# Moving the second-to-last tile's top layers behind the last tile's Gram products, with new buffers for the tail, and earlier transposes during tile 0

A Trainium2 kernel in raw Bass, reviewed for correctness before it was run.

## The reference

~~~python
import numpy as np
import jax
import jax.numpy as jnp
def _softmax(x, axis=-1):
    return jax.nn.softmax(x, axis=axis)
def _gelu(x):
    return jax.nn.gelu(x, approximate=True)
def _silu(x):
    return jax.nn.silu(x)
def _sigmoid(x):
    return jax.nn.sigmoid(x)
def _layernorm(x, axis=-1, eps=1e-05):
    m = jnp.mean(x, axis=axis, keepdims=True)
    v = jnp.var(x, axis=axis, keepdims=True)
    return (x - m) / jnp.sqrt(v + eps)
def _scatter_add(tgt, idx, src, axis=0):
    return tgt.at[idx].add(src)
def _segment_sum(src, seg, n):
    return jax.ops.segment_sum(src, seg, n)
kernel_name = 'mk_dlrm_tower_d1_rec_r8_b9d384'
def setup_inputs(seed: int=0):
    np.random.seed(seed)
    _w = jnp.asarray
    def _rec_inputs():
        import jax
        import jax.numpy as jnp
        _tk = jax.random.key(seed)
        dense_ctx = jax.random.normal(jax.random.fold_in(_tk, 190), (2048, 16), jnp.float32)
        ids = jnp.stack([jax.random.randint(jax.random.fold_in(_tk, 200 + f), (2048,), 0, v, jnp.int32) for f, v in enumerate([1250, 12500, 1000, 1250, 1000, 1000, 1000, 1250, 1000, 1000, 1250, 1250, 12500, 12500, 1000, 12500, 12500, 1250, 1000, 12500, 1250, 12500, 12500, 1250, 1000, 1250, 1000, 1000, 1250, 1000, 1000, 1250])], axis=1)
        tbl_0 = 0.05 * jax.random.normal(jax.random.fold_in(_tk, 500 + 0), (1250, 256), jnp.float32)
        tbl_1 = 0.05 * jax.random.normal(jax.random.fold_in(_tk, 500 + 1), (12500, 256), jnp.float32)
        tbl_2 = 0.05 * jax.random.normal(jax.random.fold_in(_tk, 500 + 2), (1000, 256), jnp.float32)
        tbl_3 = 0.05 * jax.random.normal(jax.random.fold_in(_tk, 500 + 3), (1250, 256), jnp.float32)
        tbl_4 = 0.05 * jax.random.normal(jax.random.fold_in(_tk, 500 + 4), (1000, 256), jnp.float32)
        tbl_5 = 0.05 * jax.random.normal(jax.random.fold_in(_tk, 500 + 5), (1000, 256), jnp.float32)
        tbl_6 = 0.05 * jax.random.normal(jax.random.fold_in(_tk, 500 + 6), (1000, 256), jnp.float32)
        tbl_7 = 0.05 * jax.random.normal(jax.random.fold_in(_tk, 500 + 7), (1250, 256), jnp.float32)
        tbl_8 = 0.05 * jax.random.normal(jax.random.fold_in(_tk, 500 + 8), (1000, 256), jnp.float32)
        tbl_9 = 0.05 * jax.random.normal(jax.random.fold_in(_tk, 500 + 9), (1000, 256), jnp.float32)
        tbl_10 = 0.05 * jax.random.normal(jax.random.fold_in(_tk, 500 + 10), (1250, 256), jnp.float32)
        tbl_11 = 0.05 * jax.random.normal(jax.random.fold_in(_tk, 500 + 11), (1250, 256), jnp.float32)
        tbl_12 = 0.05 * jax.random.normal(jax.random.fold_in(_tk, 500 + 12), (12500, 256), jnp.float32)
        tbl_13 = 0.05 * jax.random.normal(jax.random.fold_in(_tk, 500 + 13), (12500, 256), jnp.float32)
        tbl_14 = 0.05 * jax.random.normal(jax.random.fold_in(_tk, 500 + 14), (1000, 256), jnp.float32)
        tbl_15 = 0.05 * jax.random.normal(jax.random.fold_in(_tk, 500 + 15), (12500, 256), jnp.float32)
        tbl_16 = 0.05 * jax.random.normal(jax.random.fold_in(_tk, 500 + 16), (12500, 256), jnp.float32)
        tbl_17 = 0.05 * jax.random.normal(jax.random.fold_in(_tk, 500 + 17), (1250, 256), jnp.float32)
        tbl_18 = 0.05 * jax.random.normal(jax.random.fold_in(_tk, 500 + 18), (1000, 256), jnp.float32)
        tbl_19 = 0.05 * jax.random.normal(jax.random.fold_in(_tk, 500 + 19), (12500, 256), jnp.float32)
        tbl_20 = 0.05 * jax.random.normal(jax.random.fold_in(_tk, 500 + 20), (1250, 256), jnp.float32)
        tbl_21 = 0.05 * jax.random.normal(jax.random.fold_in(_tk, 500 + 21), (12500, 256), jnp.float32)
        tbl_22 = 0.05 * jax.random.normal(jax.random.fold_in(_tk, 500 + 22), (12500, 256), jnp.float32)
        tbl_23 = 0.05 * jax.random.normal(jax.random.fold_in(_tk, 500 + 23), (1250, 256), jnp.float32)
        tbl_24 = 0.05 * jax.random.normal(jax.random.fold_in(_tk, 500 + 24), (1000, 256), jnp.float32)
        tbl_25 = 0.05 * jax.random.normal(jax.random.fold_in(_tk, 500 + 25), (1250, 256), jnp.float32)
        tbl_26 = 0.05 * jax.random.normal(jax.random.fold_in(_tk, 500 + 26), (1000, 256), jnp.float32)
        tbl_27 = 0.05 * jax.random.normal(jax.random.fold_in(_tk, 500 + 27), (1000, 256), jnp.float32)
        tbl_28 = 0.05 * jax.random.normal(jax.random.fold_in(_tk, 500 + 28), (1250, 256), jnp.float32)
        tbl_29 = 0.05 * jax.random.normal(jax.random.fold_in(_tk, 500 + 29), (1000, 256), jnp.float32)
        tbl_30 = 0.05 * jax.random.normal(jax.random.fold_in(_tk, 500 + 30), (1000, 256), jnp.float32)
        tbl_31 = 0.05 * jax.random.normal(jax.random.fold_in(_tk, 500 + 31), (1250, 256), jnp.float32)
        _rk = jax.random.fold_in(_tk, 7)
        W_top1 = 0.0441942 * jax.random.normal(jax.random.fold_in(_tk, 801), (512, 512), jnp.float32)
        W_top2 = 0.0441942 * jax.random.normal(jax.random.fold_in(_tk, 802), (512, 256), jnp.float32)
        W_top3 = 0.0625 * jax.random.normal(jax.random.fold_in(_tk, 803), (256, 1), jnp.float32)
        b_top1 = jnp.zeros((512,), jnp.float32)
        b_top2 = jnp.zeros((256,), jnp.float32)
        return (dense_ctx, ids, tbl_0, tbl_1, tbl_2, tbl_3, tbl_4, tbl_5, tbl_6, tbl_7, tbl_8, tbl_9, tbl_10, tbl_11, tbl_12, tbl_13, tbl_14, tbl_15, tbl_16, tbl_17, tbl_18, tbl_19, tbl_20, tbl_21, tbl_22, tbl_23, tbl_24, tbl_25, tbl_26, tbl_27, tbl_28, tbl_29, tbl_30, tbl_31, W_top1, b_top1, W_top2, b_top2, W_top3)
    dense_ctx, ids, tbl_0, tbl_1, tbl_2, tbl_3, tbl_4, tbl_5, tbl_6, tbl_7, tbl_8, tbl_9, tbl_10, tbl_11, tbl_12, tbl_13, tbl_14, tbl_15, tbl_16, tbl_17, tbl_18, tbl_19, tbl_20, tbl_21, tbl_22, tbl_23, tbl_24, tbl_25, tbl_26, tbl_27, tbl_28, tbl_29, tbl_30, tbl_31, W_top1, b_top1, W_top2, b_top2, W_top3 = _rec_inputs()
    def _L0_rec_setup():
        import jax, jax.numpy as jnp
        import numpy as np
        B, N, D = (1024, 32, 256)
        key = jax.random.key(seed)
        x = jax.random.normal(key, (B, N, D), dtype=jnp.float32)
        return {'x': x}
    _L0_rec_all = _L0_rec_setup()
    _L0_rec_in = {k: v for k, v in _L0_rec_all.items() if k in ()}
    del _L0_rec_all
    return {'dense_ctx': dense_ctx, 'ids': ids, 'tbl_0': tbl_0, 'tbl_1': tbl_1, 'tbl_2': tbl_2, 'tbl_3': tbl_3, 'tbl_4': tbl_4, 'tbl_5': tbl_5, 'tbl_6': tbl_6, 'tbl_7': tbl_7, 'tbl_8': tbl_8, 'tbl_9': tbl_9, 'tbl_10': tbl_10, 'tbl_11': tbl_11, 'tbl_12': tbl_12, 'tbl_13': tbl_13, 'tbl_14': tbl_14, 'tbl_15': tbl_15, 'tbl_16': tbl_16, 'tbl_17': tbl_17, 'tbl_18': tbl_18, 'tbl_19': tbl_19, 'tbl_20': tbl_20, 'tbl_21': tbl_21, 'tbl_22': tbl_22, 'tbl_23': tbl_23, 'tbl_24': tbl_24, 'tbl_25': tbl_25, 'tbl_26': tbl_26, 'tbl_27': tbl_27, 'tbl_28': tbl_28, 'tbl_29': tbl_29, 'tbl_30': tbl_30, 'tbl_31': tbl_31, 'W_top1': W_top1, 'b_top1': b_top1, 'W_top2': W_top2, 'b_top2': b_top2, 'W_top3': W_top3}
def reference(dense_ctx, ids, tbl_0, tbl_1, tbl_2, tbl_3, tbl_4, tbl_5, tbl_6, tbl_7, tbl_8, tbl_9, tbl_10, tbl_11, tbl_12, tbl_13, tbl_14, tbl_15, tbl_16, tbl_17, tbl_18, tbl_19, tbl_20, tbl_21, tbl_22, tbl_23, tbl_24, tbl_25, tbl_26, tbl_27, tbl_28, tbl_29, tbl_30, tbl_31, W_top1, b_top1, W_top2, b_top2, W_top3):
    import jax
    import jax.numpy as jnp
    def _L0_rec_ref(x):
        import jax, jax.numpy as jnp
        import numpy as np
        B, N, D = (1024, 32, 256)
        b, n, d = x.shape
        iu, ju = jnp.triu_indices(n, k=1)
        dots = jnp.einsum('bnd,bmd->bnm', x, x)
        return dots[:, iu, ju]
    e = jnp.stack([tbl_0[ids[:, 0]], tbl_1[ids[:, 1]], tbl_2[ids[:, 2]], tbl_3[ids[:, 3]], tbl_4[ids[:, 4]], tbl_5[ids[:, 5]], tbl_6[ids[:, 6]], tbl_7[ids[:, 7]], tbl_8[ids[:, 8]], tbl_9[ids[:, 9]], tbl_10[ids[:, 10]], tbl_11[ids[:, 11]], tbl_12[ids[:, 12]], tbl_13[ids[:, 13]], tbl_14[ids[:, 14]], tbl_15[ids[:, 15]], tbl_16[ids[:, 16]], tbl_17[ids[:, 17]], tbl_18[ids[:, 18]], tbl_19[ids[:, 19]], tbl_20[ids[:, 20]], tbl_21[ids[:, 21]], tbl_22[ids[:, 22]], tbl_23[ids[:, 23]], tbl_24[ids[:, 24]], tbl_25[ids[:, 25]], tbl_26[ids[:, 26]], tbl_27[ids[:, 27]], tbl_28[ids[:, 28]], tbl_29[ids[:, 29]], tbl_30[ids[:, 30]], tbl_31[ids[:, 31]]], axis=1)
    z = _L0_rec_ref(e)
    z = z.reshape(z.shape[0], -1)
    h = jnp.concatenate([z, dense_ctx], axis=1)
    h = jnp.maximum(h @ W_top1 + b_top1, 0.0)
    h = jnp.maximum(h @ W_top2 + b_top2, 0.0)
    y = h @ W_top3
    return y
_drawn_inputs = setup_inputs
def setup_inputs(seed=0):
    import zlib
    import numpy as np
    out = dict(_drawn_inputs(seed))
    spreads = {'b_top1': (0.0, 0.1), 'b_top2': (0.0, 0.1)}
    factors = {}
    for name, (base, spread) in spreads.items():
        noise = np.random.default_rng([zlib.crc32(name.encode()), seed]).standard_normal(out[name].shape)
        drawn = base * np.exp(spread * noise) if base else spread * noise
        out[name] = jnp.asarray(drawn.astype(out[name].dtype))
    for name, factor in factors.items():
        out[name] = (out[name] * factor).astype(out[name].dtype)
    return out
~~~

## The kernel before

This version passed the check below.

~~~python
from contextlib import ExitStack
import numpy as np
import concourse.bass as bass
import concourse.mybir as mybir
FIELDS = 32
D = 256
P = 128
BATCH = 2048
CONTEXT = 16
HALF = FIELDS // 2
PAIRS = FIELDS * (FIELDS - 1) // 2
CYCLIC = FIELDS * (HALF - 1)
HIDDEN1 = 512
HIDDEN2 = 256
SMALL_ROWS = 1000
EVEN_FIELDS = [2, 4, 5]
ODD_FIELDS = [6, 8, 9]
SMALL_FIELDS = EVEN_FIELDS + ODD_FIELDS
SMALL = len(SMALL_FIELDS)
SLOTS = SMALL_FIELDS + [f for f in range(FIELDS) if f not in SMALL_FIELDS]
TILES = BATCH // P
def pair_order():
    upper = np.zeros((FIELDS, FIELDS), np.int64)
    rows, cols = np.triu_indices(FIELDS, k=1)
    upper[rows, cols] = upper[cols, rows] = np.arange(PAIRS)
    upper = upper[np.ix_(SLOTS, SLOTS)]
    order = [upper[i, (i + k) % FIELDS] for i in range(FIELDS) for k in range(1, HALF)]
    order += [upper[i, i + HALF] for i in range(HALF)]
    order += list(range(PAIRS, PAIRS + CONTEXT))
    return np.array(order)
def dlrm_tower(nc, dense_ctx, ids, small_ids, tables, w1, b1, w2, b2, w3, out):
    fp32 = mybir.dt.float32
    fp32r = mybir.dt.float32r
    int32 = mybir.dt.int32
    ALU = mybir.AluOpType
    ACT = mybir.ActivationFunctionType
    CHUNKS = D // P
    QUADS = P // FIELDS
    GROUPS = P // QUADS
    FEATURES = PAIRS + CONTEXT
    COLS = FIELDS - 1
    KC = FEATURES // P
    M1 = HIDDEN1 // P
    ZROW = FIELDS + HALF
    SUB = 8
    SP = SMALL_ROWS // SUB
    SP_WIDE = SP // 16 * 16
    EVENS = len(EVEN_FIELDS)
    PAIRED = [list(range(f, min(f + 2, FIELDS))) for f in range(SMALL, FIELDS, 2)]
    ODD_PAIRED = [list(range(f, min(f + 2, SMALL))) for f in range(EVENS, SMALL, 2)]
    UNITS = [(0, unit) for unit in PAIRED + ODD_PAIRED]
    BEGIN = [0, len(UNITS)]
    for later in range(1, TILES):
        UNITS += [(later, unit) for unit in PAIRED]
        BEGIN.append(len(UNITS))
    PLACES = 9
    ACT_UNITS = [0, 2, 4, 6, 8, 10, 12]
    RING = 4
    LOOK_AFTER = [2, 5, 8, 11]
    SPLIT_AFTER = [0, 2, 5, 8]
    EARLY_AFTER = [3, 4, 5, 6]
    TURN_FEATURES_AFTER = 6
    PLACE_AFTER = 7
    LAST_LAYER1_AFTER = [7, 8, 9, 10]
    LAST_LAYER2_AFTER = 11
    PARTS = 8
    GPP = GROUPS // PARTS
    BANK_GROUPS = GROUPS // 2
    HALVES = 2
    WIDE = 2 * COLS
    LAST_BANKS = 4
    LAST_GROUPS = GROUPS // LAST_BANKS
    AT_ONCE = 2
    STEPS = SUB // AT_ONCE
    IDS_RING = 3
    OUTS = 4 * CHUNKS
    LOOKUPS, FIRST = [], {}
    for step in range(-1, TILES):
        FIRST[step] = len(LOOKUPS)
        n = step + 1
        if step == -1:
            LOOKUPS += [(f, 0, 2) for f in range(EVENS)] + [(EVENS, 1, 2)]
        elif n < TILES and n % 2 == 0:
            LOOKUPS += [(f, n, 2) for f in range(EVENS)]
        elif n < TILES:
            LOOKUPS += [(f, n, min(2, TILES - n)) for f in range(EVENS + (n == 1), SMALL)]
    FIRST[TILES] = len(LOOKUPS)
    PRODUCTS = CHUNKS * SUB * 2
    ctx = ExitStack()
    with ctx:
        def sbuf(name, shape, dt=fp32):
            return ctx.enter_context(nc.sbuf_tensor(name, shape, dt))
        def psum(name, shape):
            return ctx.enter_context(nc.psum_tensor(name, shape, fp32))
        def sem(name):
            return ctx.enter_context(nc.semaphore(name))
        row_ids = sbuf("row_ids", [P, TILES, FIELDS], int32)
        ids_across = sbuf("ids_across", [P, IDS_RING, 2 * P], int32)
        row_numbers = sbuf("row_numbers", [SP, SUB], int32)
        sub_row = sbuf("sub_row", [SP, SUB])
        one_hot = [sbuf(f"one_hot{i}", [SP, SUB, 2 * P], fp32r) for i in range(2)]
        with nc.sbuf_tensor("landed", [SP, SMALL, SUB, 2, D], fp32) as landed:
            pass
        small = sbuf("small", [SP, SMALL, SUB, 2, D], fp32r)
        rows = sbuf("rows", [P, PLACES, 2, D])
        turned = sbuf("turned", [P, CHUNKS, P, FIELDS])
        ahead = sbuf("ahead", [P, SMALL, CHUNKS, 2 * P])
        products = sbuf("products", [P, COLS * (ZROW + 1)])
        area = sbuf("area", [P, SUB * D])
        w1_sb = sbuf("w1_sb", [P, KC, HIDDEN1])
        w2_sb = sbuf("w2_sb", [P, M1, HIDDEN2])
        w3_sb = sbuf("w3_sb", [P, HIDDEN2])
        b1_sb = sbuf("b1_sb", [P, M1])
        b2_sb = sbuf("b2_sb", [P, HIDDEN2])
        ident = sbuf("ident", [P, P])
        y_sb = sbuf("y_sb", [P, TILES])
        quad_ps = psum("quad_ps", [P, LAST_BANKS, 512])
        gram_ps = quad_ps[:, 0:2, :]
        turn_ps = [psum(f"turn_ps{i}", [P, 512]) for i in range(RING - 2)] + [quad_ps[:, b, :] for b in (2, 3)]
        look_ps = psum("look_ps", [P, 512])
        top_ps = psum("top_ps", [P, KC * P])
        features = area[:, 0:FEATURES]
        features_t = area[:, FEATURES:2 * FEATURES].rearrange("p (k s) -> p k s", k=KC)
        hidden1 = area[:, 2 * FEATURES:3 * FEATURES].rearrange("p (m s) -> p m s", m=M1)
        last_h1 = [top_ps, look_ps, turn_ps[0], turn_ps[1]]
        last_h2 = turn_ps[2]
        spare_ps = turn_ps[0]
        weighted = area[:, 3 * FEATURES:3 * FEATURES + HIDDEN2]
        y_rows = area[0:TILES, 0:P]
        high_ps = [bank[0:SP, 0:AT_ONCE * D].rearrange("p (r d) -> p r d", r=AT_ONCE)
                   for bank in (gram_ps[:, 1, :], top_ps)]
        square = products[:, 0:COLS * ZROW].rearrange("p (i j) -> p i j", j=ZROW)
        diagonal = products[:, :].rearrange("p (i k) -> p i k", k=ZROW + 1)
        row_ids_in = [sem(f"row_ids_in{i}") for i in range(2)]
        ids_across_in = [sem(f"ids_across_in{i}") for i in range(IDS_RING)]
        dense_in = sem("dense_in")
        weights_in = sem("weights_in")
        table_in = [sem(f"table_in{i}") for i in range(SMALL)]
        gathered = [sem(f"gathered{i}") for i in range(PLACES)]
        row_numbers_ready = sem("row_numbers_ready")
        ident_zero = sem("ident_zero")
        ident_ready = sem("ident_ready")
        sub_row_ready = sem("sub_row_ready")
        high_copied = sem("high_copied")
        low_parts = sem("low_parts")
        high_ready = sem("high_ready")
        one_hot_made = sem("one_hot_made")
        looked_up = sem("looked_up")
        look_kept = sem("look_kept")
        act_placed = sem("act_placed")
        dve_placed = sem("dve_placed")
        turn_done = sem("turn_done")
        act_kept = sem("act_kept")
        dve_kept = sem("dve_kept")
        gram_done = sem("gram_done")
        last_gram_done = sem("last_gram_done")
        act_aligned = sem("act_aligned")
        dve_aligned = sem("dve_aligned")
        unfolded = sem("unfolded")
        last_wrapped = sem("last_wrapped")
        dve_picked = sem("dve_picked")
        wrapped = sem("wrapped")
        picked = sem("picked")
        ft_done = sem("ft_done")
        ft_kept = sem("ft_kept")
        h1_done = sem("h1_done")
        last_h1_done = sem("last_h1_done")
        h1_kept = sem("h1_kept")
        h2_done = sem("h2_done")
        h2_kept = sem("h2_kept")
        y_done = sem("y_done")
        y_turned = sem("y_turned")
        y_kept = sem("y_kept")
        y_out = sem("y_out")
        PICKS = 3
        LOADED = KC + 4
        def by_act(n):
            return n - BEGIN[UNITS[n][0]] in ACT_UNITS
        def n_act_kept(n):
            return sum(by_act(m) for m in range(n + 1))
        def n_dve_kept(n):
            return sum(not by_act(m) for m in range(n + 1))
        def n_gathered(n):
            return 16 * sum(len(UNITS[m][1]) for m in range(n % PLACES, n + 1, PLACES))
        def n_ids(n):
            return 16 * (n // IDS_RING + 1)
        block = ctx.enter_context(nc.Block())
        @block.sync
        def _(sp):
            def load_ids(n):
                f, t, tiles = LOOKUPS[n]
                if n >= IDS_RING:
                    sp.wait_ge(one_hot_made, n - IDS_RING + 1)
                sp.dma_start(ids_across[:, n % IDS_RING, 0:tiles * P],
                             small_ids[f, t * P:(t + tiles) * P].partition_broadcast(P),
                             ).then_inc(ids_across_in[n % IDS_RING], 16)
            def load_table(i):
                table = tables[i].rearrange("(p r) d -> p r d", r=SUB)
                sp.dma_start(landed[0:SP_WIDE, i, :, 1, :], table[0:SP_WIDE, :, :]).then_inc(table_in[i], 16)
                sp.dma_start(landed[SP_WIDE:SP, i, :, 1, :], table[SP_WIDE:SP, :, :]).then_inc(table_in[i], 16)
            def load_dense(t):
                if t > 0:
                    sp.wait_ge(ft_done, t)
                sp.dma_start(features[:, PAIRS:FEATURES], dense_ctx[t * P:(t + 1) * P, :]).then_inc(dense_in, 16)
            sp.dma_start(row_ids[:, 0, :], ids[:, 0, :]).then_inc(row_ids_in[0], 16)
            load_ids(0)
            load_table(0)
            load_ids(1)
            load_ids(2)
            load_table(1)
            sp.dma_start(row_ids[:, 1:TILES, :], ids[:, 1:TILES, :]).then_inc(row_ids_in[1], 16)
            load_ids(3)
            load_ids(4)
            for i in range(2, SMALL):
                load_table(i)
            load_dense(0)
            sp.dma_start(w2_sb[:, :, :], w2.rearrange("(k p) n -> p k n", p=P)).then_inc(weights_in, 16)
            sp.dma_start(w3_sb[:, :], w3.rearrange("n a -> (a n)").partition_broadcast(P)).then_inc(weights_in, 16)
            sp.dma_start(b1_sb[:, :], b1).then_inc(weights_in, 16)
            sp.dma_start(b2_sb[:, :], b2.partition_broadcast(P)).then_inc(weights_in, 16)
            for c in range(KC):
                sp.dma_start(w1_sb[:, c, :], w1[c * P:(c + 1) * P, :]).then_inc(weights_in, 16)
            load_ids(5)
            for t in range(TILES):
                if t + 2 in FIRST:
                    for n in range(FIRST[t + 1], FIRST[t + 2]):
                        load_ids(n)
                if t + 1 < TILES:
                    load_dense(t + 1)
            sp.wait_ge(y_kept, 1)
            sp.dma_start(out.rearrange("(t p) a -> t (p a)", p=P), y_rows).then_inc(y_out, 16)
            sp.wait_ge(y_out, 16)
        @block.gpsimd
        def _(pool):
            def gather(n):
                t, unit = UNITS[n]
                if n == 0 or n == BEGIN[1]:
                    pool.wait_ge(row_ids_in[t], 16)
                if n >= PLACES:
                    pool.wait_ge(turn_done, n - PLACES + 1)
                for j, f in enumerate(unit):
                    pool.indirect_dma_start(
                        out=rows[:, n % PLACES, j, :], out_offset=None, in_=tables[f],
                        in_offset=bass.IndirectOffsetOnAxis(ap=row_ids[:, t, f:f + 1], axis=0),
                    ).then_inc(gathered[n % PLACES], 16)
            pool.memset(ident[:, :], 0.0).then_inc(ident_zero, 1)
            pool.wait_ge(ident_zero, 1)
            pool.affine_select(out=ident[:, :], in_=ident[:, :], compare_op=ALU.not_equal, fill=1.0,
                               base=0, pattern=[[-1, P]], channel_multiplier=1).then_inc(ident_ready, 1)
            pool.iota(row_numbers[:, :], pattern=[[1, SUB]], base=0,
                      channel_multiplier=SUB).then_inc(row_numbers_ready, 1)
            for n in range(len(UNITS)):
                gather(n)
        @block.tensor
        def _(pe):
            def turn(n):
                _, unit = UNITS[n]
                pe.wait_ge(gathered[n % PLACES], n_gathered(n))
                if n >= RING:
                    if by_act(n - RING):
                        pe.wait_ge(act_kept, n_act_kept(n - RING))
                    else:
                        pe.wait_ge(dve_kept, n_dve_kept(n - RING))
                for c in range(CHUNKS):
                    for j in range(len(unit)):
                        at = (c * len(unit) + j) * P
                        last = pe.transpose(turn_ps[n % RING][:, at:at + P],
                                            rows[:, n % PLACES, j, c * P:(c + 1) * P], ident[:, :])
                last.then_inc(turn_done, 1)
            def look_up(n, first, end):
                f, _, tiles = LOOKUPS[n]
                width = tiles * P
                if first == 0:
                    pe.wait_ge(one_hot_made, n + 1)
                    if n < SMALL:
                        pe.wait_ge(low_parts, (f + 1) * STEPS)
                    if n > 0:
                        pe.wait_ge(look_kept, n)
                for k in range(first, end):
                    c, r, part = k // (2 * SUB), k // 2 % SUB, k % 2
                    last = pe.matmul(look_ps[:, c * width:(c + 1) * width],
                                     small[:, f, r, part, c * P:(c + 1) * P], one_hot[n % 2][:, r, 0:width],
                                     start=(r == 0 and part == 0), stop=(r == SUB - 1 and part == 1))
                if end == PRODUCTS:
                    last.then_inc(looked_up, 1)
            def gram(t, portion):
                if portion == 0:
                    pe.wait_ge(act_kept, n_act_kept(BEGIN[t + 1] - 1))
                    pe.wait_ge(dve_kept, n_dve_kept(BEGIN[t + 1] - 1))
                    pe.wait_ge(act_placed, t + 1)
                    if t > 0:
                        pe.wait_ge(dve_placed, t)
                    if t > 0:
                        pe.wait_ge(unfolded, t)
                if t == 0 and portion == PARTS // 2:
                    pe.wait_ge(low_parts, SMALL * STEPS)
                for g in range(portion * GPP, (portion + 1) * GPP):
                    at = g % BANK_GROUPS * COLS
                    for c in range(CHUNKS):
                        for q in range(QUADS):
                            s = q * FIELDS + g
                            last = pe.matmul(gram_ps[q * FIELDS:(q + 1) * FIELDS, g // BANK_GROUPS, at:at + COLS],
                                             turned[:, c, s, :], turned[:, c, s, 0:COLS],
                                             start=(c == 0), stop=(c == CHUNKS - 1))
                if portion == PARTS - 1:
                    last.then_inc(gram_done, 1)
            def last_gram(portion):
                t = TILES - 1
                if portion == 0:
                    pe.wait_ge(act_kept, n_act_kept(BEGIN[t + 1] - 1))
                    pe.wait_ge(dve_kept, n_dve_kept(BEGIN[t + 1] - 1))
                    pe.wait_ge(act_placed, t + 1)
                    if t > 0:
                        pe.wait_ge(dve_placed, t)
                    pe.wait_ge(unfolded, t)
                for g in range(portion * GPP, (portion + 1) * GPP):
                    at = g % LAST_GROUPS * WIDE
                    for c in range(CHUNKS):
                        for h in range(HALVES):
                            s = QUADS * g + 2 * h
                            pair = turned[:, c, s:s + 2, :]
                            last = pe.matmul(quad_ps[h * 2 * FIELDS:(h + 1) * 2 * FIELDS, g // LAST_GROUPS, at:at + WIDE],
                                             pair.rearrange("d s f -> d (s f)"), pair[:, :, 0:COLS], start=(c == 0), stop=(c == CHUNKS - 1))
                if (portion + 1) * GPP % LAST_GROUPS == 0:
                    last.then_inc(last_gram_done, 1)
            def turn_features(t):
                pe.wait_ge(picked, t * PICKS + 1)
                if t == TILES - 1:
                    pe.wait_ge(dve_picked, 1)
                if t > 0:
                    pe.wait_ge(y_done, t)
                for c in range(KC):
                    if c == KC - 1:
                        if t < TILES - 1:
                            pe.wait_ge(picked, (t + 1) * PICKS)
                        else:
                            pe.wait_ge(picked, t * PICKS + 2)
                            pe.wait_ge(dve_picked, 2)
                        pe.wait_ge(dense_in, (t + 1) * 16)
                    last = pe.transpose(top_ps[:, c * P:(c + 1) * P], features[:, c * P:(c + 1) * P], ident[:, :])
                last.then_inc(ft_done, 1)
            def layer1(t, m):
                if m == 0:
                    pe.wait_ge(ft_kept, t + 1)
                    if t == 0:
                        pe.wait_ge(weights_in, 16 * LOADED)
                bank = last_h1[m] if t == TILES - 1 else top_ps
                for c in range(KC):
                    last = pe.matmul(bank[:, m * P:(m + 1) * P], w1_sb[:, c, m * P:(m + 1) * P],
                                     features_t[:, c, :], start=(c == 0), stop=(c == KC - 1))
                if t == TILES - 1:
                    last.then_inc(last_h1_done, 1)
                elif m == M1 - 1:
                    last.then_inc(h1_done, 1)
            def layer2(t):
                if t < TILES - 1:
                    pe.wait_ge(h1_kept, (t + 1) * M1)
                for c in range(M1):
                    if t == TILES - 1:
                        pe.wait_ge(h1_kept, t * M1 + c + 1)
                    last = pe.matmul((last_h2 if t == TILES - 1 else top_ps)[:, 0:HIDDEN2], hidden1[:, c, :],
                                     w2_sb[:, c, :], start=(c == 0), stop=(c == M1 - 1))
                last.then_inc(h2_done, 1)
            def keep_running(times):
                for _ in range(times):
                    pe.matmul(spare_ps[:, :], ident[:, :], w1_sb[:, 0, :], start=True, stop=True)
            def turn_all(t):
                for i in range(len(EARLY_AFTER), BEGIN[t + 1] - BEGIN[t]):
                    turn(BEGIN[t] + i)
                    if i == TURN_FEATURES_AFTER:
                        turn_features(t - 1)
                    if t == TILES - 1 and i in LAST_LAYER1_AFTER:
                        layer1(t - 1, LAST_LAYER1_AFTER.index(i))
                    if t == TILES - 1 and i == LAST_LAYER2_AFTER:
                        layer2(t - 1)
                if t < TILES - 1:
                    for m in range(M1):
                        layer1(t - 1, m)
            def look_between(t, k):
                made = FIRST[t + 1] - FIRST[t]
                for n in range(made):
                    begin, end = (n * (PARTS + 1) + made - 1) // made, ((n + 1) * (PARTS + 1) + made - 1) // made
                    if begin <= k < end:
                        look_up(FIRST[t] + n, PRODUCTS * (k - begin) // (end - begin),
                                PRODUCTS * (k + 1 - begin) // (end - begin))
            pe.wait_ge(ident_ready, 1)
            for i in range(BEGIN[1]):
                turn(i)
                if i in LOOK_AFTER:
                    look_up(LOOK_AFTER.index(i), 0, PRODUCTS)
            for t in range(TILES):
                if t > 0:
                    turn_all(t)
                for k in range(PARTS):
                    look_between(t, k)
                    if t < TILES - 1:
                        gram(t, k)
                    else:
                        last_gram(k)
                    if 0 < t < TILES - 1 and k == 0:
                        layer2(t - 1)
                    if k in EARLY_AFTER and t + 1 < TILES:
                        turn(BEGIN[t + 1] + EARLY_AFTER.index(k))
                look_between(t, PARTS)
            keep_running(2)
            turn_features(TILES - 1)
            for m in range(M1):
                layer1(TILES - 1, m)
            layer2(TILES - 1)
            pe.wait_ge(y_done, TILES)
            pe.transpose(top_ps[0:TILES, 0:P], y_sb[:, :], ident[:, :]).then_inc(y_turned, 1)
        @block.scalar
        def _(act):
            def keep_turned(n):
                t, unit = UNITS[n]
                act.wait_ge(turn_done, n + 1)
                if t > 0:
                    act.wait_ge(gram_done, t)
                f = unit[0]
                act.activation(turned[:, :, :, f:f + len(unit)],
                               turn_ps[n % RING][:, 0:CHUNKS * len(unit) * P].rearrange(
                                   "p (c f s) -> p c s f", c=CHUNKS, f=len(unit)), ACT.Copy).then_inc(act_kept, 1)
            def keep_looked_up(n):
                f, _, tiles = LOOKUPS[n]
                act.wait_ge(looked_up, n + 1)
                if n >= FIRST[1]:
                    act.wait_ge(dve_placed, LOOKUPS[n][1] - 1)
                act.activation(ahead[:, f, :, 0:tiles * P],
                               look_ps[:, 0:CHUNKS * tiles * P].rearrange("p (c s) -> p c s", c=CHUNKS),
                               ACT.Copy).then_inc(look_kept, 1)
            def place(t):
                act.wait_ge(look_kept, FIRST[t] if t > 0 else EVENS)
                if t > 0:
                    act.wait_ge(gram_done, t)
                fs, half = (slice(EVENS, SMALL), 1 - t % 2) if t > 0 else (slice(0, EVENS), 0)
                act.activation(turned[:, :, :, fs].rearrange("p c s f -> p f c s"),
                               ahead[:, fs, :, half * P:(half + 1) * P], ACT.Copy).then_inc(act_placed, 1)
            def pick(t):
                act.wait_ge(unfolded, t + 1)
                act.activation(square[:, FIELDS - HALF + 1:COLS, FIELDS:ZROW],
                               square[:, FIELDS - HALF + 1:COLS, 0:HALF], ACT.Copy).then_inc(wrapped, 1)
                act.wait_ge(wrapped, t + 1)
                if t > 0:
                    act.wait_ge(ft_done, t)
                cyclic = features[:, 0:CYCLIC].rearrange("p (i k) -> p i k", i=FIELDS)
                act.activation(cyclic[:, 0:COLS, :], diagonal[:, 0:COLS, 1:HALF], ACT.Copy).then_inc(picked, 1)
                act.activation(cyclic[:, COLS, :], square[:, 0:HALF - 1, COLS], ACT.Copy).then_inc(picked, 1)
                act.activation(features[:, CYCLIC:PAIRS], diagonal[:, 0:HALF, HALF], ACT.Copy).then_inc(picked, 1)
            def align(b):
                act.wait_ge(last_gram_done, b + 1)
                both = quad_ps[:, b, 0:LAST_GROUPS * WIDE].rearrange("p (g h j) -> p h g j", h=2, j=COLS)
                for q in (1, 3):
                    at = slice(q * FIELDS, (q + 1) * FIELDS)
                    act.activation(both[at, 0, :, :], both[at, 1, :, :], ACT.Copy).then_inc(act_aligned, 1)
            def last_pick():
                act.wait_ge(unfolded, TILES)
                act.wait_ge(ft_done, TILES - 1)
                cyclic = features[:, 0:CYCLIC].rearrange("p (i k) -> p i k", i=FIELDS)
                act.activation(cyclic[:, 0:FIELDS - HALF + 1, :], diagonal[:, 0:FIELDS - HALF + 1, 1:HALF],
                               ACT.Copy).then_inc(picked, 1)
                act.activation(features[:, CYCLIC:PAIRS], diagonal[:, 0:HALF, HALF], ACT.Copy).then_inc(picked, 1)
            def keep_features(t):
                act.wait_ge(ft_done, t + 1)
                if t > 0:
                    act.wait_ge(h1_done, t)
                act.activation(features_t, top_ps[:, :].rearrange("p (k s) -> p k s", k=KC),
                               ACT.Copy).then_inc(ft_kept, 1)
            def keep_hidden1(t):
                if t < TILES - 1:
                    act.wait_ge(h1_done, t + 1)
                if t == 0:
                    act.wait_ge(weights_in, 16 * LOADED)
                else:
                    act.wait_ge(h2_done, t)
                for m in range(M1):
                    if t == TILES - 1:
                        act.wait_ge(last_h1_done, m + 1)
                    bank = last_h1[m] if t == TILES - 1 else top_ps
                    act.activation(hidden1[:, m, :], bank[:, m * P:(m + 1) * P], ACT.Relu,
                                   bias=b1_sb[:, m:m + 1]).then_inc(h1_kept, 1)
            def split_high(i):
                act.wait_ge(table_in[i], 32)
                act.activation(small[:, i, :, 0, :], landed[:, i, :, 1, :], ACT.Copy).then_inc(high_ready, 1)
                act.wait_ge(high_ready, i + 1)
                for k in range(STEPS):
                    n = i * STEPS + k
                    if n >= 2:
                        act.wait_ge(low_parts, n - 1)
                    act.activation(high_ps[n % 2], small[:, i, k * AT_ONCE:(k + 1) * AT_ONCE, 0, :],
                                   ACT.Copy).then_inc(high_copied, 1)
            for i in range(BEGIN[1]):
                if i in ACT_UNITS:
                    keep_turned(i)
                if i in SPLIT_AFTER:
                    split_high(SPLIT_AFTER.index(i))
                if i in LOOK_AFTER[:EVENS]:
                    keep_looked_up(LOOK_AFTER.index(i))
                if i == LOOK_AFTER[EVENS]:
                    place(0)
            keep_looked_up(EVENS)
            for i in range(len(SPLIT_AFTER), SMALL):
                split_high(i)
            for t in range(TILES):
                if t > 0:
                    keep_turned(BEGIN[t] + ACT_UNITS[0])
                    keep_turned(BEGIN[t] + ACT_UNITS[1])
                    if FIRST[t] > FIRST[t - 1]:
                        keep_looked_up(FIRST[t] - 1)
                    pick(t - 1)
                    keep_turned(BEGIN[t] + ACT_UNITS[2])
                    keep_turned(BEGIN[t] + ACT_UNITS[3])
                    keep_features(t - 1)
                    keep_turned(BEGIN[t] + ACT_UNITS[4])
                    place(t)
                    keep_turned(BEGIN[t] + ACT_UNITS[5])
                    if t == TILES - 1:
                        keep_hidden1(t - 1)
                    keep_turned(BEGIN[t] + ACT_UNITS[6])
                    if t < TILES - 1:
                        keep_hidden1(t - 1)
                for n in range(FIRST[t], FIRST[t + 1] - 1):
                    keep_looked_up(n)
            align(0)
            align(2)
            last_pick()
            keep_features(TILES - 1)
            keep_hidden1(TILES - 1)
            act.wait_ge(y_turned, 1)
            act.activation(y_rows, top_ps[0:TILES, 0:P], ACT.Copy).then_inc(y_kept, 1)
        @block.vector
        def _(dve):
            def keep_turned(n):
                t, unit = UNITS[n]
                dve.wait_ge(turn_done, n + 1)
                if t > 0:
                    dve.wait_ge(gram_done, t)
                f = unit[0]
                dve.tensor_copy(turned[:, :, :, f:f + len(unit)],
                                turn_ps[n % RING][:, 0:CHUNKS * len(unit) * P].rearrange(
                                    "p (c f s) -> p c s f", c=CHUNKS, f=len(unit))).then_inc(dve_kept, 1)
            def place_evens(t):
                dve.wait_ge(look_kept, FIRST[t])
                dve.wait_ge(gram_done, t)
                dve.tensor_copy(turned[:, :, :, 0:EVENS].rearrange("p c s f -> p f c s"),
                                ahead[:, 0:EVENS, :, t % 2 * P:(t % 2 + 1) * P]).then_inc(dve_placed, 1)
            def unfold(t):
                dve.wait_ge(gram_done, t + 1)
                if t > 0:
                    dve.wait_ge(picked, t * PICKS)
                grams = gram_ps[:, :, 0:BANK_GROUPS * COLS].rearrange("p b (g j) -> p j b g", j=COLS)
                dve.transpose(square[:, 0:COLS, 0:FIELDS], grams).then_inc(unfolded, 1)
            def align(b):
                dve.wait_ge(last_gram_done, b + 1)
                both = quad_ps[:, b, 0:LAST_GROUPS * WIDE].rearrange("p (g h j) -> p h g j", h=2, j=COLS)
                for q in (1, 3):
                    at = slice(q * FIELDS, (q + 1) * FIELDS)
                    dve.tensor_copy(both[at, 0, :, :], both[at, 1, :, :]).then_inc(dve_aligned, 1)
            def last_unfold():
                dve.wait_ge(picked, (TILES - 1) * PICKS)
                dve.wait_ge(act_aligned, 4)
                dve.wait_ge(dve_aligned, 4)
                grams = quad_ps[:, :, 0:LAST_GROUPS * WIDE].rearrange("p b (g h j) -> p h j b g", h=2, j=COLS)
                dve.transpose(square[:, 0:COLS, 0:FIELDS], grams[:, 0, :, :, :]).then_inc(unfolded, 1)
            def last_pick():
                dve.wait_ge(unfolded, TILES)
                dve.tensor_copy(square[:, FIELDS - HALF + 1:COLS, FIELDS:ZROW],
                                square[:, FIELDS - HALF + 1:COLS, 0:HALF]).then_inc(last_wrapped, 1)
                dve.wait_ge(last_wrapped, 1)
                dve.wait_ge(ft_done, TILES - 1)
                cyclic = features[:, 0:CYCLIC].rearrange("p (i k) -> p i k", i=FIELDS)
                dve.tensor_copy(cyclic[:, FIELDS - HALF + 1:COLS, :],
                                diagonal[:, FIELDS - HALF + 1:COLS, 1:HALF]).then_inc(dve_picked, 1)
                dve.tensor_copy(cyclic[:, COLS, :], square[:, 0:HALF - 1, COLS]).then_inc(dve_picked, 1)
            def last_layers(t):
                dve.wait_ge(h2_done, t + 1)
                if t == 0:
                    dve.wait_ge(weights_in, 16 * LOADED)
                else:
                    dve.wait_ge(y_done, t)
                bank = last_h2 if t == TILES - 1 else top_ps
                biased = bank[:, HIDDEN2:2 * HIDDEN2]
                dve.tensor_tensor(biased, bank[:, 0:HIDDEN2], b2_sb[:, :], ALU.add).then_inc(h2_kept, 1)
                dve.wait_ge(h2_kept, t + 1)
                dve.scalar_tensor_tensor(out=weighted, in0=biased, scalar=0.0, in1=w3_sb[:, :],
                                         op0=ALU.max, op1=ALU.mult, accum_out=y_sb[:, t:t + 1]).then_inc(y_done, 1)
            def split_low(i):
                for k in range(STEPS):
                    n, part = i * STEPS + k, slice(k * AT_ONCE, (k + 1) * AT_ONCE)
                    dve.wait_ge(high_copied, n + 1)
                    dve.tensor_tensor(small[:, i, part, 1, :], landed[:, i, part, 1, :], high_ps[n % 2],
                                             ALU.subtract).then_inc(low_parts, 1)
            def make_one_hot(n):
                _, _, tiles = LOOKUPS[n]
                width = tiles * P
                dve.wait_ge(ids_across_in[n % IDS_RING], n_ids(n))
                if n >= 2:
                    dve.wait_ge(looked_up, n - 1)
                for r in range(SUB):
                    last = dve.tensor_scalar(one_hot[n % 2][:, r, 0:width], ids_across[0:SP, n % IDS_RING, 0:width],
                                             sub_row[:, r:r + 1], None, ALU.is_equal)
                last.then_inc(one_hot_made, 1)
            dve.wait_ge(row_numbers_ready, 1)
            dve.tensor_copy(sub_row[:, :], row_numbers[:, :]).then_inc(sub_row_ready, 1)
            dve.wait_ge(sub_row_ready, 1)
            make_one_hot(0)
            make_one_hot(1)
            for i in range(BEGIN[1]):
                if i not in ACT_UNITS:
                    keep_turned(i)
                if i in SPLIT_AFTER:
                    split_low(SPLIT_AFTER.index(i))
                if i in LOOK_AFTER[:2]:
                    make_one_hot(LOOK_AFTER.index(i) + 2)
            make_one_hot(EVENS + 1)
            for i in range(len(SPLIT_AFTER), SMALL):
                split_low(i)
            for t in range(TILES):
                if t > 0:
                    unfold(t - 1)
                    for n in range(BEGIN[t], BEGIN[t + 1]):
                        if not by_act(n):
                            keep_turned(n)
                        if n - BEGIN[t] == PLACE_AFTER:
                            place_evens(t)
                for k, n in enumerate(range(FIRST[t] + 1, FIRST[t + 1] + 1)):
                    if n < len(LOOKUPS):
                        make_one_hot(n)
                    if k == 0 and t > 0:
                        last_layers(t - 1)
                if t == TILES - 1:
                    last_layers(t - 1)
            align(1)
            align(3)
            last_unfold()
            last_pick()
            last_layers(TILES - 1)
def kernel(**inputs):
    import concourse.bacc as bacc
    from concourse.bass_utils import run_bass_kernel_spmd
    nc = bacc.Bacc("TRN2", target_bir_lowering=False, num_devices=1)
    laid = {name: np.ascontiguousarray(a) for name, a in inputs.items()}
    laid["W_top1"] = np.ascontiguousarray(laid["W_top1"][pair_order()])
    by_slot = laid["ids"][:, SLOTS]
    by_slot[-P:] = by_slot[-P:].reshape(P // FIELDS, FIELDS, -1).transpose(1, 0, 2).reshape(P, -1)
    laid["small_ids"] = np.ascontiguousarray(by_slot[:, :SMALL].T)
    laid["ids"] = np.ascontiguousarray(by_slot.reshape(TILES, P, FIELDS).transpose(1, 0, 2))
    laid["b_top1"] = np.ascontiguousarray(laid["b_top1"].reshape(-1, P).T)
    arrays, aps = {}, {}
    for name, a in laid.items():
        arrays[f"in_{name}"] = a
        aps[name] = nc.dram_tensor(f"in_{name}", a.shape, mybir.dt.from_np(a.dtype), kind="ExternalInput").ap()
    out = nc.dram_tensor("out_y", (BATCH, 1), mybir.dt.float32, kind="ExternalOutput").ap()
    dlrm_tower(nc, aps["dense_ctx"], aps["ids"], aps["small_ids"], [aps[f"tbl_{f}"] for f in SLOTS],
               aps["W_top1"], aps["b_top1"], aps["W_top2"], aps["b_top2"], aps["W_top3"], out)
    r = run_bass_kernel_spmd(nc, [arrays], core_ids=[0])
    return r.results[0]["out_y"]
~~~

## The change

The rewrite fills TensorE's idle time at both ends of the kernel. During tile 0 the first four transposes of tile 1 move to Gram portions 0 to 3, ahead of the wait for the split tables. At the end, layers 1 and 2 of tile 14 run after the last Gram products, so real work replaces the dummy `keep_running` matmuls while the last features are aligned, unfolded and picked. VectorE takes tile 14's bias and ReLU, and tile 15 gets its own transposed features and hidden layer inside `products`, so the two tiles can be in flight together.

~~~diff
--- before.py
+++ after.py
@@ -58,12 +58,12 @@
     RING = 4
     LOOK_AFTER = [2, 5, 8, 11]
     SPLIT_AFTER = [0, 2, 5, 8]
     EARLY_AFTER = [3, 4, 5, 6]
+    FIRST_EARLY_AFTER = [0, 1, 2, 3]
     TURN_FEATURES_AFTER = 6
     PLACE_AFTER = 7
-    LAST_LAYER1_AFTER = [7, 8, 9, 10]
-    LAST_LAYER2_AFTER = 11
+    LAST_FEATURES_AFTER = 2
     PARTS = 8
     GPP = GROUPS // PARTS
     BANK_GROUPS = GROUPS // 2
     HALVES = 2
@@ -121,16 +121,19 @@
         top_ps = psum("top_ps", [P, KC * P])
         features = area[:, 0:FEATURES]
         features_t = area[:, FEATURES:2 * FEATURES].rearrange("p (k s) -> p k s", k=KC)
         hidden1 = area[:, 2 * FEATURES:3 * FEATURES].rearrange("p (m s) -> p m s", m=M1)
-        last_h1 = [top_ps, look_ps, turn_ps[0], turn_ps[1]]
-        last_h2 = turn_ps[2]
-        spare_ps = turn_ps[0]
+        last_h1 = [top_ps, look_ps, turn_ps[2], turn_ps[3]]
+        last_h2 = turn_ps[0]
+        late_h1 = turn_ps[0]
+        late_h2 = turn_ps[1]
         weighted = area[:, 3 * FEATURES:3 * FEATURES + HIDDEN2]
         y_rows = area[0:TILES, 0:P]
         high_ps = [bank[0:SP, 0:AT_ONCE * D].rearrange("p (r d) -> p r d", r=AT_ONCE)
                    for bank in (gram_ps[:, 1, :], top_ps)]
         square = products[:, 0:COLS * ZROW].rearrange("p (i j) -> p i j", j=ZROW)
+        last_features_t = products[:, 0:FEATURES].rearrange("p (k s) -> p k s", k=KC)
+        last_hidden1 = products[:, FEATURES:2 * FEATURES].rearrange("p (m s) -> p m s", m=M1)
         diagonal = products[:, :].rearrange("p (i k) -> p i k", k=ZROW + 1)
         row_ids_in = [sem(f"row_ids_in{i}") for i in range(2)]
         ids_across_in = [sem(f"ids_across_in{i}") for i in range(IDS_RING)]
         dense_in = sem("dense_in")
@@ -165,8 +168,9 @@
         ft_kept = sem("ft_kept")
         h1_done = sem("h1_done")
         last_h1_done = sem("last_h1_done")
         h1_kept = sem("h1_kept")
+        late_h1_kept = sem("late_h1_kept")
         h2_done = sem("h2_done")
         h2_kept = sem("h2_kept")
         y_done = sem("y_done")
         y_turned = sem("y_turned")
@@ -326,9 +330,12 @@
             def turn_features(t):
                 pe.wait_ge(picked, t * PICKS + 1)
                 if t == TILES - 1:
                     pe.wait_ge(dve_picked, 1)
-                if t > 0:
+                if t == TILES - 1:
+                    pe.wait_ge(y_done, t - 1)
+                    pe.wait_ge(ft_kept, t)
+                elif t > 0:
                     pe.wait_ge(y_done, t)
                 for c in range(KC):
                     if c == KC - 1:
                         if t < TILES - 1:
@@ -343,37 +350,37 @@
                 if m == 0:
                     pe.wait_ge(ft_kept, t + 1)
                     if t == 0:
                         pe.wait_ge(weights_in, 16 * LOADED)
-                bank = last_h1[m] if t == TILES - 1 else top_ps
+                bank = last_h1[m] if t == TILES - 1 else late_h1 if t == TILES - 2 else top_ps
+                turned_features = last_features_t if t == TILES - 1 else features_t
                 for c in range(KC):
                     last = pe.matmul(bank[:, m * P:(m + 1) * P], w1_sb[:, c, m * P:(m + 1) * P],
-                                     features_t[:, c, :], start=(c == 0), stop=(c == KC - 1))
+                                     turned_features[:, c, :], start=(c == 0), stop=(c == KC - 1))
                 if t == TILES - 1:
                     last.then_inc(last_h1_done, 1)
                 elif m == M1 - 1:
                     last.then_inc(h1_done, 1)
             def layer2(t):
-                if t < TILES - 1:
+                bank, hidden = top_ps, hidden1
+                if t < TILES - 2:
                     pe.wait_ge(h1_kept, (t + 1) * M1)
+                elif t == TILES - 2:
+                    pe.wait_ge(late_h1_kept, M1)
+                    bank = late_h2
+                else:
+                    bank, hidden = last_h2, last_hidden1
                 for c in range(M1):
                     if t == TILES - 1:
-                        pe.wait_ge(h1_kept, t * M1 + c + 1)
-                    last = pe.matmul((last_h2 if t == TILES - 1 else top_ps)[:, 0:HIDDEN2], hidden1[:, c, :],
+                        pe.wait_ge(h1_kept, (t - 1) * M1 + c + 1)
+                    last = pe.matmul(bank[:, 0:HIDDEN2], hidden[:, c, :],
                                      w2_sb[:, c, :], start=(c == 0), stop=(c == M1 - 1))
                 last.then_inc(h2_done, 1)
-            def keep_running(times):
-                for _ in range(times):
-                    pe.matmul(spare_ps[:, :], ident[:, :], w1_sb[:, 0, :], start=True, stop=True)
             def turn_all(t):
                 for i in range(len(EARLY_AFTER), BEGIN[t + 1] - BEGIN[t]):
                     turn(BEGIN[t] + i)
                     if i == TURN_FEATURES_AFTER:
                         turn_features(t - 1)
-                    if t == TILES - 1 and i in LAST_LAYER1_AFTER:
-                        layer1(t - 1, LAST_LAYER1_AFTER.index(i))
-                    if t == TILES - 1 and i == LAST_LAYER2_AFTER:
-                        layer2(t - 1)
                 if t < TILES - 1:
                     for m in range(M1):
                         layer1(t - 1, m)
             def look_between(t, k):
@@ -398,15 +405,19 @@
                     else:
                         last_gram(k)
                     if 0 < t < TILES - 1 and k == 0:
                         layer2(t - 1)
-                    if k in EARLY_AFTER and t + 1 < TILES:
-                        turn(BEGIN[t + 1] + EARLY_AFTER.index(k))
+                    early_after = EARLY_AFTER if t > 0 else FIRST_EARLY_AFTER
+                    if k in early_after and t + 1 < TILES:
+                        turn(BEGIN[t + 1] + early_after.index(k))
                 look_between(t, PARTS)
-            keep_running(2)
-            turn_features(TILES - 1)
+            for m in range(M1):
+                layer1(TILES - 2, m)
+                if m == LAST_FEATURES_AFTER:
+                    turn_features(TILES - 1)
             for m in range(M1):
                 layer1(TILES - 1, m)
+            layer2(TILES - 2)
             layer2(TILES - 1)
             pe.wait_ge(y_done, TILES)
             pe.transpose(top_ps[0:TILES, 0:P], y_sb[:, :], ident[:, :]).then_inc(y_turned, 1)
         @block.scalar
@@ -460,24 +471,25 @@
                                ACT.Copy).then_inc(picked, 1)
                 act.activation(features[:, CYCLIC:PAIRS], diagonal[:, 0:HALF, HALF], ACT.Copy).then_inc(picked, 1)
             def keep_features(t):
                 act.wait_ge(ft_done, t + 1)
-                if t > 0:
+                if 0 < t < TILES - 1:
                     act.wait_ge(h1_done, t)
-                act.activation(features_t, top_ps[:, :].rearrange("p (k s) -> p k s", k=KC),
+                act.activation(last_features_t if t == TILES - 1 else features_t, top_ps[:, :].rearrange("p (k s) -> p k s", k=KC),
                                ACT.Copy).then_inc(ft_kept, 1)
             def keep_hidden1(t):
                 if t < TILES - 1:
                     act.wait_ge(h1_done, t + 1)
                 if t == 0:
                     act.wait_ge(weights_in, 16 * LOADED)
-                else:
+                elif t < TILES - 1:
                     act.wait_ge(h2_done, t)
+                hidden = last_hidden1 if t == TILES - 1 else hidden1
                 for m in range(M1):
                     if t == TILES - 1:
                         act.wait_ge(last_h1_done, m + 1)
                     bank = last_h1[m] if t == TILES - 1 else top_ps
-                    act.activation(hidden1[:, m, :], bank[:, m * P:(m + 1) * P], ACT.Relu,
+                    act.activation(hidden[:, m, :], bank[:, m * P:(m + 1) * P], ACT.Relu,
                                    bias=b1_sb[:, m:m + 1]).then_inc(h1_kept, 1)
             def split_high(i):
                 act.wait_ge(table_in[i], 32)
                 act.activation(small[:, i, :, 0, :], landed[:, i, :, 1, :], ACT.Copy).then_inc(high_ready, 1)
@@ -512,10 +524,8 @@
                     keep_features(t - 1)
                     keep_turned(BEGIN[t] + ACT_UNITS[4])
                     place(t)
                     keep_turned(BEGIN[t] + ACT_UNITS[5])
-                    if t == TILES - 1:
-                        keep_hidden1(t - 1)
                     keep_turned(BEGIN[t] + ACT_UNITS[6])
                     if t < TILES - 1:
                         keep_hidden1(t - 1)
                 for n in range(FIRST[t], FIRST[t + 1] - 1):
@@ -570,15 +580,21 @@
                 cyclic = features[:, 0:CYCLIC].rearrange("p (i k) -> p i k", i=FIELDS)
                 dve.tensor_copy(cyclic[:, FIELDS - HALF + 1:COLS, :],
                                 diagonal[:, FIELDS - HALF + 1:COLS, 1:HALF]).then_inc(dve_picked, 1)
                 dve.tensor_copy(cyclic[:, COLS, :], square[:, 0:HALF - 1, COLS]).then_inc(dve_picked, 1)
+            def keep_late_hidden1():
+                dve.wait_ge(h1_done, TILES - 1)
+                dve.wait_ge(h2_done, TILES - 2)
+                for m in range(M1):
+                    dve.tensor_scalar(hidden1[:, m, :], late_h1[:, m * P:(m + 1) * P], b1_sb[:, m:m + 1], 0.0,
+                                      ALU.add, ALU.max).then_inc(late_h1_kept, 1)
             def last_layers(t):
                 dve.wait_ge(h2_done, t + 1)
                 if t == 0:
                     dve.wait_ge(weights_in, 16 * LOADED)
                 else:
                     dve.wait_ge(y_done, t)
-                bank = last_h2 if t == TILES - 1 else top_ps
+                bank = last_h2 if t == TILES - 1 else late_h2 if t == TILES - 2 else top_ps
                 biased = bank[:, HIDDEN2:2 * HIDDEN2]
                 dve.tensor_tensor(biased, bank[:, 0:HIDDEN2], b2_sb[:, :], ALU.add).then_inc(h2_kept, 1)
                 dve.wait_ge(h2_kept, t + 1)
                 dve.scalar_tensor_tensor(out=weighted, in0=biased, scalar=0.0, in1=w3_sb[:, :],
@@ -626,14 +642,14 @@
                     if n < len(LOOKUPS):
                         make_one_hot(n)
                     if k == 0 and t > 0:
                         last_layers(t - 1)
-                if t == TILES - 1:
-                    last_layers(t - 1)
             align(1)
             align(3)
             last_unfold()
             last_pick()
+            keep_late_hidden1()
+            last_layers(TILES - 2)
             last_layers(TILES - 1)
 def kernel(**inputs):
     import concourse.bacc as bacc
     from concourse.bass_utils import run_bass_kernel_spmd
~~~

## The check

The check is the build for the chip, then a run in the instruction-level simulator with its race detector on. The run must end, and the outputs must be finite and agree with the reference within bounds. The ways it can end:

A. it passes
B. a data race: two accesses to the same memory (SBUF, PSUM or DRAM) that nothing orders, a PSUM bank conflict among them
C. a semaphore race: a wait that different increments can meet, or an increment or clear that is not ordered with a wait and can change what the wait sees
D. deadlock or hang: instructions wait on each other for ever, whether the build finds the cycle, the simulator stops, or the run times out
E. NaN or inf turns up in an output or on the way
F. wrong values: finite, but they differ from the reference by more than the check allows
G. a read of memory that was never written or still holds another tile's data, or an access out of bounds
H. the build refuses the kernel: no space, an operand or instruction that the hardware rules do not allow, or a check of the builder such as low-precision accumulation
I. the chip stops the program with an error

## The review, before the run

Numbers used: TILES = 16, BEGIN[1] = 15, BEGIN[15] = 197, BEGIN[16] = 210, FIRST[15] = FIRST[16] = 48, PICKS = 3, M1 = 4.

**Aliasing of `products` (largest new risk).** `last_features_t` takes columns 0:512 and `last_hidden1` takes 512:1024 of 1519. Both lie over `square` and `diagonal`.
- The last readers are ACT's two picks (`picked` 46, 47) and DVE's two (`dve_picked` 1, 2).
- `turn_features(15)` waits for `picked` 46 and 47 and for `dve_picked` 1 and 2 before its last chunk. `keep_features(15)` then waits for `ft_done` 16, so every pick precedes the overwrite.
- DVE's wrap copy precedes its picks through `last_wrapped`.
- Layer 1 of tile 15 reads after `ft_kept` 16 and finds all 512 columns written.

**`features_t` and `hidden1`.** Tile 14 still reads `features_t` late, but `keep_features(15)` no longer writes it, so dropping the `h1_done` wait there is sound. `keep_late_hidden1` writes `hidden1` after `dve.wait_ge(h2_done, TILES - 2)`, which is 14, so layer2(13) has finished reading. `layer2(14)` waits for `late_h1_kept` 4.

**`top_ps`.** `turn_features(15)` now waits for `y_done` 14 and `ft_kept` 15. These cover `last_layers(13)` and `keep_features(14)`, the bank's last users. Tile 14's layers no longer touch it. The final transpose follows `h1_kept` 57 to 60, hence ACT's read of `last_h1[0]`.

**`turn_ps[0]` and `turn_ps[1]`.**
- Units 208 and 209 used them last. `last_gram(0)` waited for every `act_kept` and `dve_kept` up to unit 209.
- Layer 1 of tile 14 fills bank 0 with four groups, each closed before the next starts. `turn_features(15)` in between writes another bank.
- DVE reads only after `h1_done` 15.
- `layer2(15)` reuses bank 0 behind `layer2(14)`, which waited for DVE's four reads. Meanwhile `last_layers(14)` works in bank 1, so TensorE and DVE are in different banks.

**Quad banks 2 and 3 and `look_ps` as `last_h1`.** The aligns reach DVE through `act_aligned` and `dve_aligned`. `last_unfold` precedes `dve_picked`, which TensorE has waited for. The last `look_ps` read reaches TensorE through `look_kept` 48 and `dve_placed` 15.

**Counts.**
- `h1_kept` is 56 after tile 13, and ACT skips tile 14. `layer2(15)` waits for `(t - 1) * M1 + c + 1`, which is 57 to 60, matching tile 15's four increments.
- `h1_done` reaches 15, `h2_done` 16, and `h2_kept` and `y_done` 16.
- `last_layers(13)` still runs in trip 14, where `n` = 46 to 48 gives a `k == 0` pass. Trip 15's range is empty, so tiles 14 and 15 run exactly once, at the tail.

**Deadlock.** TensorE stops inside `turn_features(15)` between layer1(14,2) and layer1(14,3). It needs picks that DVE makes before `keep_late_hidden1`, and those need `picked` 45, `ft_done` 15 and the aligns. DVE then needs `h1_done` 15, which follows with no further wait. Layer 1 of tile 15 needs only ACT. No cycle exists. The dense load for tile 15 needs `ft_done` 15, set in `turn_all(15)`.

**Tile 0 reorder.** Turns 15 to 18 wait for units 11 to 14 to be kept, which gram(0, 0) already required, and for gathers 15 to 18, which need at most `turn_done` 10. They write quad bank 3, `turn_ps[0]`, `turn_ps[1]` and quad bank 2. The table split uses quad bank 1 and `top_ps`, and gram portions 0 to 3 use bank 0. `turn_all` still starts at unit 4.

**Operands and numerics.** `tensor_scalar(..., b1_sb[:, m:m+1], 0.0, ALU.add, ALU.max)` has the argument order of the existing one-hot call and computes relu(h + b). Its only tensor input is in PSUM and its output is fp32 SBUF. DVE saw `weights_in` complete in `last_layers(0)`. No use of a removed name remains.

The place that deserves the least trust is the overwrite of `products`, since its ordering passes through TensorE rather than a direct wait. The chain closes.

A 93%, B 3%, C 0.5%, D 1.5%, E 0.3%, F 0.8%, G 0.3%, H 0.5%, I 0.1%
Forecast: A

## The result

The version passed the check. It also gave the right result on a Trainium2 chip.

## Why

No earlier try and no run with a part left out is shown. The explanation below is therefore read from the code; the passing check and the right result on the chip agree with it. Every slip named here was not run.

**`products` used a second time.** `last_features_t` and `last_hidden1` cover columns 0:1024 of 1519, which still hold tile 15's unfolded Gram values. `turn_features(TILES - 1)` waits for `picked` 46 and 47 and for `dve_picked` 1 and 2, so every pick has read `products` by then. Its last transpose raises `ft_done` to 16, and ACT waits for that before `keep_features` writes. A `ft_done` increment placed ahead of the last pick waits would have let ACT overwrite columns still being picked.

**No cycle at the tail.** In TensorE's code, `turn_features(15)` stands after `layer1(14, 2)` and before `layer1(14, 3)`, which raises `h1_done` to 15. In VectorE's code, `last_pick()` stands before `keep_late_hidden1()`, which waits for that 15. TensorE therefore waits for picks that VectorE makes before VectorE waits for that 15. With `keep_late_hidden1()` before `last_pick()`, each would have waited for the other.

Two removed waits matter in the same way.
- The old `pe.wait_ge(y_done, t)` would ask for 15. That count comes from `last_layers(14)`, which needs `layer2(14)`, further down TensorE's own code. The new waits for `y_done` 14 and `ft_kept` 15 still cover the last users of `top_ps`.
- ACT's old `keep_hidden1(t - 1)` in the last trip stood before its final `keep_turned`. It would have waited for `h1_done` 15 while `last_gram(0)`, earlier in TensorE's code, waited for that `keep_turned`.

**Counts.** ACT no longer handles tile 14's hidden layer, so `h1_kept` ends at 14 × 4 + 4 = 60. `layer2(15)` waits for `(t - 1) * M1 + c + 1`, which is 57 to 60. The old `t * M1 + c + 1` asks for 61 to 64 and would hang. VectorE's four increments go to a separate `late_h1_kept`, so no wait on `h1_kept` can be met by the wrong engine.

**`hidden1` and `features_t`.** `dve.wait_ge(h2_done, TILES - 2)` makes `layer2(13)` finish reading before VectorE writes `hidden1`. Tile 15 writes neither buffer. Had it still written `features_t`, dropping the `h1_done` wait would have let ACT write while `layer1(14, 3)` read.

**Banks.** `late_h1` and `late_h2` are `turn_ps[0]` and `turn_ps[1]`, last used by units 208 and 209. `last_gram(0)` waits until both are kept. `layer2(15)` writes `turn_ps[0]` again only after `layer2(14)` has waited for VectorE's four reads. While it does so, `last_layers(14)` may be working in `turn_ps[1]`, a different bank. If `last_h2` shared `late_h2`, TensorE could write while VectorE read.

**Tile 0.** The earlier turns 15 to 18 write quad bank 3, `turn_ps[0]`, `turn_ps[1]` and quad bank 2. The table split uses quad bank 1 and `top_ps`.

The evidence does not settle whether each wait is necessary, how much margin the order has, or whether the change made the kernel faster.

## On a chip

The check's race detector counts a PSUM bank conflict as a fault in the simulator. On a chip, the Trainium skill's page "PSUM — Partial Sum Buffer" says, two of TensorE, VectorE and ScalarE that meet in one PSUM bank and quadrant raise an error, and data can be wrong. Here the code keeps the concurrent accesses traced above in separate banks, and the chip run gave the right result. How many chip runs there were is not shown.

## The review in hindsight

The review forecast the pass correctly. The deciding step was the tail order: TensorE "needs picks that DVE makes before `keep_late_hidden1`", followed by `h1_done` 15 "with no further wait". That shows that the new mutual dependence between the two engines around the last picks is not a cycle. The counts of 57 to 60 for `h1_kept` and the route of the `products` overwrite through `ft_done` 16 were worked out with real values.

There is a real gap, without consequence. The tile 0 paragraph counts the waits of the turns and the banks, but not the `look_up` that `look_between(0, 0)` issues before `gram(0, 0)`. Lookup 4 has slot 4, so TensorE waits there for `low_parts` 20, meaning that five of the six tables are already split before the first early turn. Only the last table's split can overlap the gram portions. The wait closes no cycle: of TensorE, the splits it waits for need only units and lookups that stand earlier in TensorE's code.

The review also did not say why the removed waits had to go: the old `y_done` wait in `turn_features` and ACT's old `keep_hidden1` call would each have closed a cycle.

## What to carry to other kernels

When one stage of a pipeline is moved later, recount every semaphore it used to raise and every wait that assumed its old place, including waits in stages that did not move. Write the tail of each engine in code order and check that no chain of waits, through however many engines, leads back to a later point of the engine it started from. When a buffer is given a second use, follow the semaphore of each earlier reader and writer through every engine up to the new writer. Where PSUM is reused, check that two engines active at the same time are in different banks.
